# A change to a kernel

A Trainium2 kernel in raw Bass. Each change is traced through the code before it is run; then its result is given, and at the end why.

## The inputs

From the reference program:

~~~python
kernel_name = 'mk_gnn_ffn_d1_gnn_r8_eab8f3'
~~~

The reference program's inputs, by name, type and shape:

~~~text
x: float32 [12500, 256]
src: int32 [212500]
dst: int32 [212500]
L0_gnn_W1: float32 [256, 256]
L0_gnn_att_src1: float32 [1, 4, 64]
L0_gnn_att_dst1: float32 [1, 4, 64]
L0_gnn_b1: float32 [256]
L0_gnn_W2: float32 [256, 256]
L0_gnn_att_src2: float32 [1, 4, 64]
L0_gnn_att_dst2: float32 [1, 4, 64]
L0_gnn_b2: float32 [256]
L0_ffn_Wr: float32 [256, 8]
L0_ffn_br: float32 [8]
L0_ffn_W1: float32 [8, 256, 512]
L0_ffn_b1: float32 [8, 512]
L0_ffn_W2: float32 [8, 512, 256]
L0_ffn_b2: float32 [8, 256]
L0_ffn_gamma: float32 [256]
L0_ffn_beta: float32 [256]
~~~

## The kernel

This version passes the check below. Parts that the changes do not touch are left out, as marked.

~~~python
from contextlib import ExitStack
import concourse.bass as bass
from concourse import mybir
ALU = mybir.AluOpType
ACT = mybir.ActivationFunctionType
AX = mybir.AxisListType
F32 = mybir.dt.float32
BF16 = mybir.dt.bfloat16
I32 = mybir.dt.int32
P = 128
NBLK = 125
# ... lines 12 to 18 stand in the diff
LN_EPS = 1e-5
RSQRT_MAGIC = float(0x5F3759DF)
TOP_K = 2
class Chain:
# ... lines 23 to 32 stand in the diff
        for b in range(first):
            before = self.n
            body(b, b // 2, b % 2)
            per = self.n - before
        start = self.n
        if pairs:
            with self.eng.Fori(0, pairs) as i:
                for u in range(2):
                    self.base, self.n = i * (2 * per) + (start + u * per), 0
                    body(i * 2 + (first + u), i + first // 2, u)
                    assert self.n == per, (self.n, per)
        self.base, self.n = 0, start + per * 2 * pairs
        for b in range(total - last, total):
            body(b, b // 2, b % 2)
def build(nc, x, src, dst, W1, as1, ad1, b1, W2, as2, ad2, b2, Wr, br, fW1, fb1, fW2, fb2, gamma, beta, out):
    N, D = x.shape
    E, = src.shape
    C = D // HEADS
    KT = D // P
    NX, F = Wr.shape[1], fW1.shape[2]
    FT = F // P
    NB = N // NBLK
    NG = NB // GRP
    HW = D + HEADS
    HWX = D + 2 * HEADS
    GW = D + 2 * HEADS + 1
# ... lines 59 to 63 left out
    NGROUPS_ST = (T + STG - 1) // STG
# ... lines 65 to 72 left out
    tables = [dram("table1", (N, HW)), dram("table2", (N, HW))]
    x1_d = dram("x1_d", (N, D))
    xn_d = dram("xn_d", (N, D))
    xT_d = dram("xT_d", (KT, P, N))
    with ExitStack() as ctx:
        def sb(name, shape, dt=F32):
            return ctx.enter_context(nc.sbuf_tensor(name, shape, dt))
# ... lines 80 to 90 stand in the diff
        bias = [sb("bias1", [NBLK, D]), sb("bias2", [NBLK, D])]
        gamma_b, beta_b = sb("gamma_b", [NBLK, D]), sb("beta_b", [NBLK, D])
        wext = [sb("wext1", [P, KT, HWX]), sb("wext2", [P, KT, HWX])]
        wT = sb("wT", [P, KT, D])
# ... lines 95 to 97 left out
        G = [sb(f"G{q}", [P, T, GW]) for q in range(2)]
        dst_i = hid[0][:].rearrange("p n c -> p (n c)")[0:ER, 0:EC].bitcast(I32)
# ... lines 100 to 102 left out
        samp_b = G[0][:].rearrange("p t n -> p (t n)")[0:NB, 0:ER * NS]
        samp_lt = G[1][:].rearrange("p t n -> p (t n)")[0:NB, 0:ER * NS]
        first_node = sb("first_node", [NB, 1])
        st_f = sb("st_f", [NB, 8])
        st_i = sb("st_i", [NB, 1], I32)
        swin = sb("swin", [NB, SAMP], I32)
        swin_lt = sb("swin_lt", [NB, SAMP])
        starts_i = sb("starts_i", [1, NB], I32)
        xg = [sb(f"xg{q}", [NBLK, GRP, D]) for q in range(2)]
        xng = [sb(f"xng{q}", [NBLK, GRP, D]) for q in range(2)]
        stats = sb("stats", [NBLK, GRP, 6])
        mv = sb("mv", [NBLK, GRP, 2])
        rs = sb("rs", [NBLK, 6, GRP])
        rs_i = sb("rs_i", [NBLK, 2, GRP], I32)
# ... lines 117 to 130 stand in the diff
        penF = [sb(f"penF{q}", [P, HEADS, T + 1]) for q in range(2)]
        penB = [sb(f"penB{q}", [P, HEADS, T + 1]) for q in range(2)]
        whole = [sb(f"whole{q}", [P, 2, HEADS]) for q in range(2)]
        vF = sb("vF", [P, HEADS, T + 1])
        vB = sb("vB", [P, HEADS, T + 1])
        rF = sb("rF", [P, HEADS, T + 1])
        rB = sb("rB", [P, HEADS, T + 1])
        row_pen = sb("row_pen", [HEADS, 2, P])
        carF = sb("carF", [HEADS, P + 1])
        carB = sb("carB", [HEADS, P + 1])
        runmax = sb("runmax", [P, T, HEADS])
        alpha = sb("alpha", [P, T, HEADS])
        logit = sb("logit", [P, T, HEADS])
        self_s = sb("self_s", [NBLK, 8, HEADS])
        hs = sb("hs", [NBLK, D])
        num = sb("num", [NBLK, D])
        h1 = sb("h1", [NBLK, D])
        hT = [sb(f"hT{q}", [P, KT, NBLK]) for q in range(2)]
        x1 = [sb(f"x1{q}", [NBLK, D]) for q in range(2)]
# ... lines 150 to 164 left out
        wait_here = sem("wait_here")
        dve_s, act_s = sem("dve_chain"), sem("act_chain")
        s_const, s_in, s_in2, s_wT, s_wTc, s_att, s_watt, s_wext = (sem(n) for n in (
            "s_const", "s_in", "s_in2", "s_wT", "s_wTc", "s_att", "s_watt", "s_wext"))
        s_dst, s_dstf, s_pad, s_sampd, s_sampb, s_idx, s_swin, s_st, s_stT, s_starts = (sem(n) for n in (
            "s_dst", "s_dstf", "s_pad", "s_sampd", "s_sampb", "s_idx", "s_swin", "s_st", "s_stT", "s_starts"))
        x_ok = [sem(f"x_ok{q}") for q in range(2)]
        x_norm, xt_done, xt_copied, h_done, h_copied = (sem(n) for n in ("x_norm", "xt_done", "xt_copied", "h_done", "h_copied"))
        tab_st = [sem(f"tab_st{q}") for q in range(2)]
# ... lines 174 to 180 stand in the diff
                d[n] = [sem(f"{n}_l{l}_{q}") for q in range(2)]
            L.append(d)
        r_mean, r_logit, r_exp, r_sel, r_w, r_wb, r_load, r_ready, r_in, r_exp2, r_exp3, r_arg, r_arg2, r_arg3 = (sem(n) for n in (
            "r_mean", "r_logit", "r_exp", "r_sel", "r_w", "r_wb", "r_load", "r_ready", "r_in", "r_exp2", "r_exp3", "r_arg", "r_arg2", "r_arg3"))
        f_ok = [sem(f"f_ok{q}") for q in range(2)]
        f_st = [sem(f"f_st{q}") for q in range(2)]
        f_hid, f_gelu, f_out, f_read, f_done = (sem(n) for n in ("f_hid", "f_gelu", "f_out", "f_read", "f_done"))
# ... lines 188 to 193 left out
        def rsqrt(ch, eps_var, n, r, ri):
            v, y, t = r[:, 1, 0:n], r[:, 0, 0:n], r[:, 2, 0:n]
            vec = nc.vector
            ch.link(vec.tensor_scalar(v, eps_var, LN_EPS, None, ALU.add))
            ch.link(vec.tensor_scalar(ri[:, 0, 0:n], v.bitcast(I32), 1, None, ALU.logical_shift_right))
            ch.link(vec.tensor_scalar(y.bitcast(I32), ri[:, 0, 0:n], -1.0, RSQRT_MAGIC, ALU.mult, ALU.add))
            for _ in range(3):
                ch.link(vec.tensor_tensor(t, y, y, ALU.mult))
                ch.link(vec.tensor_tensor(t, t, v, ALU.mult))
                ch.link(vec.tensor_scalar(t, t, -0.5, 1.5, ALU.mult, ALU.add))
                ch.link(vec.tensor_tensor(y, y, t, ALU.mult))
        block = ctx.enter_context(nc.Block())
        @block.sync
        def _(sp):
            ch = Chain(sp, None)
            with nc.allow_non_contiguous_dma(reason="attention vectors and samples, one element a row"):
# ... lines 210 to 221 left out
                sp.dma_start(dpad[bass.ds(1, E)].rearrange("(p k) -> p k", p=ER), dst_f).then_inc(s_pad, 16)
                sp.dma_start(dpad[0:1].rearrange("(a n) -> a n", a=1), sentinel[:, 0:1]).then_inc(s_pad, 16)
                sp.dma_start(dpad[bass.ds(E + 1, 1)].rearrange("(a n) -> a n", a=1), sentinel[:, 1:2]).then_inc(s_pad, 16)
# ... lines 225 to 227 left out
            def table_group(g, half, q):
                sp.wait_ge(h_copied, g * GRP + GRP)
                sp.dma_start(tabrows[0][:, bass.ds(g * GRP, GRP), :], hout[q][:, :, 0:HW]).then_inc(tab_st[q], 16)
                if not isinstance(g, int) or g < NG - 2:
                    sp.wait_ge(x_norm, g + 1)
                    sp.dma_start(xg[q][:], xrows[:, bass.ds(g * GRP + 2 * GRP, GRP), :]).then_inc(x_ok[q], 16)
# ... lines 234 to 238 left out
            for l in range(2):
                s = L[l]
                def load_edges(b, q, s=s):
                    at = sp.value_load(starts_i[0:1, bass.ds(b, 1)], min_val=0, max_val=E - CAP)
                    sp.dma_start(src_w[q][:], src[bass.ds(at, CAP)].rearrange("(p k) -> p k", p=P)).then_inc(s["src_ok"][q], 16)
                    window = dpad[bass.ds(at, CAP)]
                    sp.dma_start(dst_w[q][:], bass.AP(window.tensor, window.offset, [[T, P], [1, T + 2]])).then_inc(s["dst_ok"][q], 16)
                def load_nodes(b, q, s=s, l=l):
                    sp.dma_start(hself[q][:], tabrows[l][:, bass.ds(b, 1), :].rearrange("p b d -> p (b d)")).then_inc(s["self_ok"][q], 16)
                    if l == 1:
                        sp.dma_start(xres[q][:], xrows[:, bass.ds(b, 1), :].rearrange("p b d -> p (b d)")).then_inc(s["xres_ok"][q], 16)
# ... lines 250 to 253 left out
                def store_block(b, q, s=s, l=l):
                    if l == 0:
                        sp.wait_ge(s["hh_copied"], b + 1)
                        sp.dma_start(tabrows[1][:, bass.ds(b, 1), :].rearrange("p b d -> p (b d)"),
                                     hout[q][:, 0, 0:HW]).then_inc(s["stored"][q], 16)
                    else:
                        sp.wait_ge(s["feat_ok"], b + 1)
                        sp.dma_start(x1rows[:, bass.ds(b, 1), :].rearrange("p b d -> p (b d)"), x1[q][:]).then_inc(s["stored"][q], 16)
                        sp.dma_start(xnrows[:, bass.ds(b, 1), :].rearrange("p b d -> p (b d)"), xn2[q][:]).then_inc(s["stored"][q], 16)
                        sp.wait_ge(s["ft_copied"], b + 1)
                        sp.dma_start(xT_d.rearrange("t p n -> p t n")[:, :, bass.ds(b * NBLK, NBLK)], hT[q][:]).then_inc(s["stored2"][q], 16)
                def agg_block(b, half, q, s=s, l=l):
                    if not (isinstance(b, int) and b >= NB - 2):
                        sp.wait_ge(s["gathered"][q], (half + 1) * (16 * T))
                        sp.wait_ge(s["onehot_ok"], b + 1)
# ... lines 269 to 281 left out
            for k in range(TOP_K):
                e = sp.value_load(sel_i[0:1, k:k + 1], min_val=0, max_val=NX - 1)
                sp.dma_start(eW1[:, k, :, :], fW1[bass.ds(e, 1), :, :].rearrange("e (t p) f -> p (e t) f", p=P)).then_inc(r_load, 16)
                sp.dma_start(eW2[:, k, :, :], fW2[bass.ds(e, 1), :, :].rearrange("e (t p) n -> p (e t) n", p=P)).then_inc(r_load, 16)
                with nc.allow_non_contiguous_dma(reason="a bias by partition"):
                    sp.dma_start(eb1[:, k, :], fb1[bass.ds(e, 1), :].rearrange("e (t p) -> p (e t)", p=P)).then_inc(r_load, 16)
                sp.dma_start(eb2[:, k, :], fb2[bass.ds(e, 1), :]).then_inc(r_load, 16)
            def load_chunk(g, q):
                sp.dma_start(fxT[q][:], xT_d.rearrange("t p n -> p t n")[:, :, bass.ds(g * CHUNK, CHUNK)]).then_inc(f_ok[q], 16)
                sp.dma_start(xng[q][:], xnrows[:, bass.ds(g * GRP, GRP), :]).then_inc(f_ok[q], 16)
                sp.dma_start(fx1[q][:], x1rows[:, bass.ds(g * GRP, GRP), :]).then_inc(f_ok[q], 16)
            for g in range(2):
                load_chunk(g, g)
            def ffn_chunk(g, half, q):
                sp.wait_ge(f_done, g + 1)
                sp.dma_start(outrows[:, bass.ds(g * GRP, GRP), :], xg[q][:]).then_inc(f_st[q], 16)
# ... lines 298 to 304 left out
        def _(pool):
            ch = Chain(pool, None)
            nc.gpsimd.memset(ident[:], 0.0).then_inc(s_const, 1)
            nc.gpsimd.iota(node_iota[:], [[1, NBLK]], base=0, channel_multiplier=0, allow_small_or_imprecise_dtypes=True).then_inc(s_const, 1)
            nc.gpsimd.iota(block_base[:], [[NBLK, NB]], base=0, channel_multiplier=0, allow_small_or_imprecise_dtypes=True).then_inc(s_const, 1)
            nc.gpsimd.iota(first_node[:], [[0, 1]], base=0, channel_multiplier=NBLK, allow_small_or_imprecise_dtypes=True).then_inc(s_const, 1)
            nc.gpsimd.iota(rt[:, 1, :], [[1, NX]], base=0, channel_multiplier=0, allow_small_or_imprecise_dtypes=True).then_inc(s_const, 1)
# ... lines 312 to 318 left out
            for l in range(2):
# ... lines 320 to 323 left out
                else:
                    for q in range(2):
                        pool.wait_ge(L[0]["stored"][q], 16 * (NB // 2))
                def gather(b, half, q, s=s, l=l):
                    pool.wait_ge(s["src_ok"][q], half * 16 + 16)
                    if not isinstance(b, int) or b >= 2:
                        pool.wait_ge(s["main_done"], b - 1)
                    elif l == 1:
                        pool.wait_ge(L[0]["main_done"], NB)
                    pool.sem_inc(wait_here, 1)
# ... lines 334 to 339 left out
        def _(pe):
            ch = Chain(pe, None)
# ... lines 342 to 382 left out
            ch.steps(NG, 2, 3, table_group)
            pe.wait_ge(s_st, 1)
            pe.transpose(p_small[0:1, 128:128 + NB], st_f[:, 4:5], ident[0:NB, 0:NB]).then_inc(s_stT, 1)
            for l in range(2):
                s = L[l]
                pe.wait_ge(h_copied, NB)
                if l == 1:
                    pe.wait_ge(L[0]["hh_copied"], NB)
                    pe.wait_ge(L[0]["epi_done"], NB)
                pe.wait_ge(s_starts, 1)
                def pre(b, q, s=s):
                    pe.wait_ge(s["onehot_done"], b + 1)
                    for gi in range(NGROUPS_ST):
                        n = b * NGROUPS_ST + gi
# ... lines 397 to 412 stand in the diff
                    f = h1 if l == 0 else xn2[q]
                    if not (isinstance(b, int) and b == 0):
                        pe.wait_ge(s["ft_copied"], b)
                    for t in range(KT):
                        m = pe.transpose(p_xt[:, t * P:t * P + NBLK], f[:, t * P:(t + 1) * P], ident[0:NBLK, 0:NBLK])
                    m.then_inc(s["ft_done"], 1)
                    if l == 0:
                        pe.wait_ge(s["ft_copied"], b + 1)
                        if not (isinstance(b, int) and b == 0):
                            pe.wait_ge(s["hh_copied"], b)
                        for t in range(KT):
                            m = pe.matmul(p_h[0:NBLK, 0:HWX], hT[q][:, t, :], wext[1][:, t, :], start=(t == 0), stop=(t == KT - 1))
                        m.then_inc(s["hh_done"], 1)
                def agg_block(b, half, q, s=s, l=l):
                    pe.wait_ge(s["ends_ok"], b + 1)
                    for i, a in enumerate((rF[:, :, T], whole[q][:, 0, :], rB[:, :, 0], whole[q][:, 1, :])):
                        m = pe.transpose(p_rows[0:HEADS, i * P:(i + 1) * P], a, ident[:])
# ... lines 430 to 445 stand in the diff
                pre(0, 0)
                ch.steps(NB, 2, 2, agg_block)
                features(NB - 1, (NB - 1) % 2)
            pe.wait_ge(r_mean, 1)
            for t in range(KT):
                m = pe.matmul(p_small[0:1, 0:NX], mean[:, t:t + 1], wr_sb[:, t, :], start=(t == 0), stop=(t == KT - 1))
            m.then_inc(r_logit, 1)
            pe.wait_ge(r_w, 1)
# ... lines 454 to 460 stand in the diff
                    c = g * (TOP_K * FT) + n
                    if not (isinstance(c, int) and c < 4):
                        pe.wait_ge(f_gelu, c - 3)
# ... lines 464 to 468 left out
                for j in range(GRP):
                    if not (isinstance(g, int) and g == 0):
                        pe.wait_ge(f_read, g * GRP + (j + 1 - GRP))
                    pe.matmul(obank[j][0:NBLK, 0:D], ones[:, 0:NBLK], eb2s[:, :], start=True, stop=False)
                    for n in range(TOP_K * FT):
                        m = pe.matmul(obank[j][0:NBLK, 0:D], hid[q][:, n, j * NBLK:(j + 1) * NBLK], eW2[:, n // FT, n % FT, :],
# ... lines 475 to 478 left out
        def _(act):
            ch = Chain(act, act_s)
            for l in range(2):
# ... lines 482 to 484 left out
                nc.scalar.copy(wT[:].rearrange("p t n -> p (t n)"), p_xt[:, 0:KT * D]).then_inc(s_wTc, 1)
# ... lines 486 to 492 left out
            def copy_x(c, k):
# ... lines 494 to 496 left out
                nc.scalar.copy(xT[k][:], xtb[k][:, 0:KT * P].rearrange("p (t n) -> p t n", t=KT)[:, :, 0:NBLK]).then_inc(xt_copied, 1)
            def table_group(g, half, q):
                for j in range(GRP):
                    c, k = g * GRP + j, j % 2
                    if not (isinstance(c, int) and c == NB - 1):
                        copy_x(c + 1, 1 - k)
                    act.wait_ge(h_done, c + 1)
                    if j == 0 and not (isinstance(g, int) and g < 2):
                        act.wait_ge(tab_st[q], half * 16)
                    nc.scalar.copy(node[0][:, bass.ds(c, 1), :].rearrange("p b n -> p (b n)"), hb[k][0:NBLK, D:HWX])
                    nc.scalar.copy(hout[q][:, j, :], hb[k][0:NBLK, 0:HWX]).then_inc(h_copied, 1)
            copy_x(0, 0)
# ... lines 509 to 521 stand in the diff
                        if not (isinstance(b, int) and b == 0):
                            act.wait_ge(s["ft_done"], b)
                        nc.scalar.activation(h1[:], num[:], ACT.Relu).then_inc(s["feat_ok"], 1)
                    act.wait_ge(s["ft_done"], b + 1)
                    if not (isinstance(b, int) and b < 2):
                        if l == 0:
                            act.wait_ge(s["hh_done"], b - 1)
                        else:
                            act.wait_ge(s["stored2"][q], half * 16)
                    elif l == 1:
                        act.wait_ge(L[0]["hh_done"], NB)
                    if l == 0:
                        nc.scalar.copy(hT[q][:], p_xt[:, 0:KT * P].rearrange("p (t n) -> p t n", t=KT)[:, :, 0:NBLK]).then_inc(s["ft_copied"], 1)
                        act.wait_ge(s["hh_done"], b + 1)
                        if not (isinstance(b, int) and b < 2):
                            act.wait_ge(s["stored"][q], half * 16)
                        elif isinstance(b, int) and b == 0:
                            act.wait_ge(tab_st[0], 16 * ((NG + 1) // 2))
                            act.wait_ge(tab_st[1], 16 * (NG // 2))
                        nc.scalar.copy(node[1][:, bass.ds(b, 1), :].rearrange("p b n -> p (b n)"), p_h[0:NBLK, D:HWX])
                        nc.scalar.copy(hout[q][:, 0, :], p_h[0:NBLK, 0:HWX]).then_inc(s["hh_copied"], 1)
                    else:
                        for t in range(KT):
# ... lines 545 to 556 stand in the diff
                        pre(b + 1, 1 - q)
                    if not (isinstance(b, int) and b == 0):
# ... lines 559 to 565 stand in the diff
                nc.scalar.activation(rt[:, 4, :], rt[:, 3, :], ACT.Exp).then_inc(done, 1)
            act.wait_ge(r_ready, 1)
            hbank = [p_st[0], p_st[1], p_expand, p_rows]
            def ffn_chunk(g, half, q):
                for n in range(TOP_K * FT):
                    c = g * (TOP_K * FT) + n
                    act.wait_ge(f_hid, c + 1)
                    if n == 0 and not (isinstance(g, int) and g < 2):
                        act.wait_ge(f_out, g * GRP - GRP)
                    nc.scalar.activation(hid[q][:, n, :], hbank[n % 4][:, 0:CHUNK], ACT.Gelu,
                                         bias=eb1[:, n // FT, n % FT:n % FT + 1]).then_inc(f_gelu, 1)
            ch.steps(NG, 2, 3, ffn_chunk)
        @block.vector
        def _(dve):
            vec = nc.vector
            ch = Chain(dve, dve_s)
            link = ch.link
# ... lines 583 to 589 left out
            dve.wait_ge(s_in, SETUP_LOADS)
            for i in range(4):
                for h in range(HEADS):
                    p0, t = (h % 2) * C, h // 2
# ... lines 594 to 599 stand in the diff
            link(vec.tensor_scalar(st_f[:, 1:2], st_f[:, 0:1], -1.0, 0.0, ALU.add, ALU.max))
            vec.tensor_copy(st_i[:], st_f[:, 1:2]).then_inc(s_idx, 1)
            dve.wait_ge(s_swin, 16)
            link(vec.tensor_scalar(swin_lt[:], swin[:], first_node[:, 0:1], None, ALU.is_lt))
            link(vec.tensor_reduce(st_f[:, 2:3], swin_lt[:], AX.X, ALU.add))
            link(vec.tensor_scalar(st_f[:, 3:4], st_f[:, 1:2], float(SAMP), st_f[:, 2:3], ALU.mult, ALU.add))
            vec.tensor_scalar(st_f[:, 4:5], st_f[:, 3:4], float(E - CAP), None, ALU.min).then_inc(s_st, 1)
            def table_group(g, half, q):
                dve.wait_ge(x_ok[q], half * 16 + 16)
                for j in range(GRP):
                    link(vec.bn_stats(stats[:, j, :], xg[q][:, j, :]))
                    dve.sem_inc(wait_here, 1)
                    link(vec.bn_aggr(mv[:, j, :], stats[:, j, :]))
                rsqrt(ch, mv[:, :, 1], GRP, rs, rs_i)
                if not (isinstance(g, int) and g < 2):
                    dve.wait_ge(xt_done, g * GRP - GRP)
                for j in range(GRP):
                    m = vec.tensor_scalar(xng[q][:, j, :], xg[q][:, j, :], mv[:, j, 0:1], rs[:, 0, j:j + 1], ALU.subtract, ALU.mult)
                m.then_inc(x_norm, 1)
            ch.steps(NG, 2, 3, table_group)
            dve.wait_ge(s_stT, 1)
            vec.tensor_copy(starts_i[:], p_small[0:1, 128:128 + NB]).then_inc(s_starts, 1)
            for t_, col in ((vF, 0), (vB, T)):
                link(vec.memset(t_[:, :, col], -BIG))
            for q in range(2):
                link(vec.memset(penF[q][:, :, 0], -BIG))
# ... lines 626 to 632 stand in the diff
                    dve.wait_ge(h_copied, NB)
# ... lines 634 to 664 stand in the diff
                    link(vec.scalar_tensor_tensor(own, own, SLOPE, own, ALU.mult, ALU.max))
                    link(vec.tensor_scalar(top, acc[:, HW:HW + HEADS], self_s[:, 5, 0:1], None, ALU.add))
                    link(vec.tensor_tensor(top, top, own, ALU.max))
                    link(vec.tensor_tensor(arg, own, top, ALU.subtract))
                    dve.sem_inc(s["sarg_ok"], 1)
# ... lines 670 to 704 stand in the diff
                    later = not (isinstance(b, int) and b == 0)
                    dve.wait_ge(s["gathered"][q], (half + 1) * (16 * T))
                    a_src = g[:, :, D:HW].rearrange("p t h -> p h t")
                    vec.tensor_copy(vF[:, :, 1:T + 1], a_src)
                    link(vec.tensor_copy(vB[:, :, 0:T], a_src))
                    def flat(a):
# ... lines 711 to 718 stand in the diff
                    dve.wait_ge(s["rows_done"], b + 1)
                    rows = p_rows[0:HEADS, :].rearrange("h (i p) -> h i p", p=P)
                    vec.tensor_copy(row_pen[:, 0, :], rows[:, 1, :])
                    link(vec.tensor_copy(row_pen[:, 1, :], rows[:, 3, :]))
# ... lines 723 to 765 stand in the diff
            dve.wait_ge(r_logit, 1)
            R = lambda i: rt[:, i, :]
            S = lambda i, k: rt[:, i, k:k + 1]
            link(vec.tensor_tensor(R(2), p_small[0:1, 0:NX], R(0), ALU.add))
            def softmax(dst_i_, src_i_, arg, done):
                link(vec.tensor_reduce(S(5, 0), R(src_i_), AX.X, ALU.max))
                vec.tensor_scalar(R(3), R(src_i_), S(5, 0), None, ALU.subtract).then_inc(arg, 1)
                dve.wait_ge(done, 1)
                link(vec.tensor_reduce(S(5, 1), R(4), AX.X, ALU.add))
                link(vec.reciprocal(S(5, 2), S(5, 1)))
                link(vec.tensor_scalar(R(dst_i_), R(4), S(5, 2), None, ALU.mult))
            softmax(6, 2, r_arg, r_exp)
            link(vec.tensor_scalar(R(7), R(6), float(N), None, ALU.mult))
# ... lines 779 to 787 left out
            for k in range(TOP_K):
                link(vec.tensor_reduce(S(15, k), R(6), AX.X, ALU.max))
                link(vec.tensor_scalar(R(11), R(6), S(15, k), None, ALU.not_equal))
                link(vec.scalar_tensor_tensor(R(12), R(11), 1024.0, R(1), ALU.mult, ALU.add))
                link(vec.tensor_reduce(S(13, k), R(12), AX.X, ALU.min))
                link(vec.tensor_scalar(R(14), R(1), S(13, k), None, ALU.is_equal))
                link(vec.scalar_tensor_tensor(R(6), R(14), -1024.0, R(6), ALU.mult, ALU.add))
# ... lines 795 to 798 left out
            link(vec.tensor_copy(wsel_b[:], p_small[:, 16:16 + TOP_K]))
            dve.wait_ge(r_load, 16 * 4 * TOP_K)
            for k in range(TOP_K):
                w = eW2[:, k, :, :].rearrange("p t n -> p (t n)")
# ... lines 803 to 809 stand in the diff
                    dve.wait_ge(f_st[q], half * 16)
                y = xg[q]
                for j in range(GRP):
                    dve.wait_ge(f_out, g * GRP + (j + 1))
                    link(vec.tensor_tensor(y[:, j, :], obank[j][0:NBLK, 0:D], xng[q][:, j, :], ALU.add))
                    dve.sem_inc(f_read, 1)
                    link(vec.bn_stats(stats[:, j, :], y[:, j, :]))
                    dve.sem_inc(wait_here, 1)
                    link(vec.bn_aggr(mv[:, j, :], stats[:, j, :]))
                rsqrt(ch, mv[:, :, 1], GRP, rs, rs_i)
                for j in range(GRP):
                    link(vec.tensor_scalar(y[:, j, :], y[:, j, :], mv[:, j, 0:1], rs[:, 0, j:j + 1], ALU.subtract, ALU.mult))
# ... lines 822 to 824 left out
                vec.tensor_tensor(y[:], y[:], fx1[q][:], ALU.add).then_inc(f_done, 1)
# ... lines 826 to 843 left out
~~~

## The check

Each version is built for the chip and then run in the instruction-level simulator with its race detector on. The run must end, and the outputs must be finite and agree with the reference within bounds. A version can fail by a data race, a semaphore race, a deadlock, NaN or inf, wrong values, a read of memory that it has not written, or a refusal by the build. The simulator fills memory that was never written with NaN and refuses most reads of bytes that still belong to an earlier tile.

## Change 1, to the kernel above

~~~diff
--- before.py
+++ after.py
@@ -12,7 +12,7 @@
 T = 18
 CAP = P * T
 HEADS = 4
-STG = 4
+STG = 8
 GRP = 4
 BIG = 1.0e30
 SLOPE = 0.2
@@ -23,10 +23,14 @@
     def __init__(self, eng, sem):
         self.eng, self.sem = eng, sem
         self.base, self.n, self.per = 0, 0, {}
-    def link(self, ins):
+    def do(self, ins):
         self.n += 1
         ins.then_inc(self.sem, 1)
-        self.eng.wait_ge(self.sem, self.base + self.n)
+        return self.n
+    def after(self, count):
+        self.eng.wait_ge(self.sem, self.base + count)
+    def link(self, ins):
+        self.after(self.do(ins))
     def steps(self, total, first, last, body):
         pairs = (total - first - last) // 2
         assert first % 2 == 0 and first >= 2 and pairs * 2 == total - first - last
@@ -80,11 +84,15 @@
         def sem(name):
             return ctx.enter_context(nc.semaphore(name))
         bank = {n: ctx.enter_context(nc.psum_tensor(n, [P, 512], F32)) for n in
-                ("p_acc", "p_st0", "p_st1", "p_expand", "p_rows", "p_xt", "p_h", "p_small")}
-        p_acc, p_expand, p_rows, p_xt, p_h, p_small = (bank[n] for n in ("p_acc", "p_expand", "p_rows", "p_xt", "p_h", "p_small"))
+                ("p_acc0", "p_acc1", "p_st0", "p_st1", "p_expand", "p_rows", "p_xt", "p_h")}
+        p_expand, p_rows, p_xt, p_h = (bank[n] for n in ("p_expand", "p_rows", "p_xt", "p_h"))
+        p_acc = [bank["p_acc0"], bank["p_acc1"]]
         p_st = [bank["p_st0"], bank["p_st1"]]
+        p_stb = [b[:, :].bitcast(BF16) for b in p_st]
+        p_small = bank["p_acc1"]
+        p_back = p_rows[:, 0:2 * HEADS]
         ident = sb("ident", [P, P])
-        zeros = sb("zeros", [P, P])
+        ident_b = sb("ident_b", [P, P], BF16)
         ones = sb("ones", [1, P])
         node_iota = sb("node_iota", [P, NBLK])
         block_base = sb("block_base", [P, NB])
@@ -117,14 +125,19 @@
         xT = [sb(f"xT{q}", [P, KT, NBLK]) for q in range(2)]
         hout = [sb(f"hout{q}", [NBLK, GRP, HWX]) for q in range(2)]
         node = [sb("node1", [NBLK, NB, 2 * HEADS]), sb("node2", [NBLK, NB, 2 * HEADS])]
+        node_parts = sb("node_parts", [NBLK, NB, 3, 2 * HEADS], BF16)
+        node_rest = sb("node_rest", [NBLK, NB, 2 * HEADS])
         src_w = [sb(f"src_w{q}", [P, T], I32) for q in range(2)]
         dst_w = [sb(f"dst_w{q}", [P, T + 2]) for q in range(2)]
         hself = [sb(f"hself{q}", [NBLK, HW]) for q in range(2)]
         xres = [sb(f"xres{q}", [NBLK, D]) for q in range(2)]
         onehot = [sb(f"onehot{q}", [P, T, NBLK]) for q in range(2)]
-        onehotT = sb("onehotT", [NBLK, T, P])
+        onehot_b = sb("onehot_b", [P, T, NBLK], BF16)
+        onehotT = sb("onehotT", [NBLK, T, P], BF16)
         node_q = [sb(f"node_q{q}", [NBLK, 2 * HEADS]) for q in range(2)]
-        dloc = sb("dloc", [P, T])
+        parts_q = [sb(f"parts_q{q}", [NBLK, 3, 2 * HEADS], BF16) for q in range(2)]
+        node_iota_b = sb("node_iota_b", [P, NBLK], BF16)
+        dloc = sb("dloc", [P, T], BF16)
         link_w = sb("link_w", [P, T + 1])
         pen = sb("pen", [P, T + 1])
         run_end = [sb(f"run_end{q}", [P, T]) for q in range(2)]
@@ -174,7 +187,7 @@
         L = []
         for l in range(2):
             d = {n: sem(f"{n}_l{l}") for n in (
-                "onehot_done", "sum_ok", "onehot_ok", "st_done", "st_copied", "expand_done", "expand_read", "whole_ok", "ends_ok", "rows_done",
+                "onehot_done", "wide_ok", "hs_ok", "sum_ok", "onehot_ok", "st_done", "st_copied", "expand_done", "expand_read", "whole_ok", "ends_ok", "rows_done",
                 "carry_ok", "back_done", "logit_ok", "exp_ok", "prod_ok", "main_done", "acc_read", "sarg_ok", "sexp_ok",
                 "feat_ok", "ft_done", "ft_copied", "hh_done", "hh_copied", "epi_done")}
             for n in ("src_ok", "dst_ok", "self_ok", "xres_ok", "gathered", "stored", "stored2"):
@@ -397,16 +410,17 @@
                         if not (isinstance(n, int) and n < 2):
                             pe.wait_ge(s["st_copied"], n - 1)
                         lo, hi = gi * STG, min(T, gi * STG + STG)
-                        bankt = p_st[(gi + q * (NGROUPS_ST % 2)) % 2]
+                        bankt = p_stb[(gi + q * (NGROUPS_ST % 2)) % 2]
                         for t in range(lo, hi):
-                            m = pe.transpose(bankt[0:NBLK, (t - lo) * P:(t - lo + 1) * P], onehot[q][:, t, :], ident[:])
+                            m = pe.transpose(bankt[0:NBLK, (t - lo) * P:(t - lo + 1) * P], onehot_b[:, t, :], ident_b[:])
                         m.then_inc(s["st_done"], 1)
                     if not (isinstance(b, int) and b == 0):
                         pe.wait_ge(s["logit_ok"], b)
                     for gi in range(NGROUPS_ST):
                         pe.wait_ge(s["st_copied"], b * NGROUPS_ST + gi + 1)
                         for t in range(gi * STG, min(T, gi * STG + STG)):
-                            m = pe.matmul(p_expand[:, t * 8:t * 8 + 8], onehotT[:, t, :], node_q[q][:, :], start=True, stop=True)
+                            for k in range(3):
+                                m = pe.matmul(p_expand[:, t * 8:t * 8 + 8], onehotT[:, t, :], parts_q[q][:, k, :], start=(k == 0), stop=(k == 2))
                     m.then_inc(s["expand_done"], 1)
                 def features(b, q, s=s, l=l):
                     pe.wait_ge(s["feat_ok"], b + 1)
@@ -430,16 +444,17 @@
                     m.then_inc(s["rows_done"], 1)
                     pe.wait_ge(s["carry_ok"], b + 1)
                     pe.sem_inc(wait_here, 1)
-                    pe.transpose(p_small[:, 0:HEADS], carF[:, 0:P], ident[0:HEADS, 0:HEADS])
-                    pe.transpose(p_small[:, HEADS:2 * HEADS], carB[:, 1:P + 1], ident[0:HEADS, 0:HEADS]).then_inc(s["back_done"], 1)
+                    pe.transpose(p_back[:, 0:HEADS], carF[:, 0:P], ident[0:HEADS, 0:HEADS])
+                    pe.transpose(p_back[:, HEADS:2 * HEADS], carB[:, 1:P + 1], ident[0:HEADS, 0:HEADS]).then_inc(s["back_done"], 1)
                     if not (isinstance(b, int) and b == NB - 1):
                         pre(b + 1, 1 - q)
-                    if not (isinstance(b, int) and b == 0):
-                        pe.wait_ge(s["acc_read"], b)
+                    if not (isinstance(b, int) and b < 2):
+                        pe.wait_ge(s["acc_read"], b - 1)
+                    pe.wait_ge(s["wide_ok"], b + 1)
                     for t in range(T):
-                        if t % 3 == 0:
-                            pe.wait_ge(s["prod_ok"], b * 6 + (t // 3 + 1))
-                        m = pe.matmul(p_acc[0:NBLK, 0:GW], onehot[q][:, t, :], G[q][:, t, :], start=(t == 0), stop=(t == T - 1))
+                        if t % 2 == 0:
+                            pe.wait_ge(s["prod_ok"], b * 9 + (t // 2 + 1))
+                        m = pe.matmul(p_acc[q][0:NBLK, 0:GW], onehot[q][:, t, :], G[q][:, t, :], start=(t == 0), stop=(t == T - 1))
                     m.then_inc(s["main_done"], 1)
                     if not (isinstance(b, int) and b == 0):
                         features(b - 1, 1 - q)
@@ -454,7 +469,7 @@
             pe.matmul(p_small[:, 16:16 + TOP_K], ones[:, :], wsel[:, :], start=True, stop=True).then_inc(r_wb, 1)
             pe.wait_ge(r_ready, 1)
             hbank = [p_st[0], p_st[1], p_expand, p_rows]
-            obank = [p_acc, p_xt, p_h, p_small]
+            obank = [p_acc[0], p_xt, p_h, p_acc[1]]
             def ffn_chunk(g, half, q):
                 pe.wait_ge(f_ok[q], half * 48 + 48)
                 for n in range(TOP_K * FT):
@@ -509,13 +524,19 @@
             ch.steps(NG, 2, 3, table_group)
             for l in range(2):
                 s = L[l]
-                def pre(b, q, s=s):
+                def pre(b, q, s=s, l=l):
+                    act.wait_ge(s["onehot_done"], b + 1)
+                    if not (isinstance(b, int) and b < 2):
+                        act.wait_ge(s["main_done"], b - 1)
+                    elif l == 1:
+                        act.wait_ge(L[0]["main_done"], NB)
                     for gi in range(NGROUPS_ST):
                         act.wait_ge(s["st_done"], b * NGROUPS_ST + gi + 1)
                         if gi == 0 and not (isinstance(b, int) and b == 0):
                             act.wait_ge(s["expand_done"], b)
                         lo, hi = gi * STG, min(T, gi * STG + STG)
-                        nc.scalar.copy(onehotT[:, lo:hi, :], p_st[(gi + q * (NGROUPS_ST % 2)) % 2][0:NBLK, 0:(hi - lo) * P].rearrange("p (t n) -> p t n", n=P)).then_inc(s["st_copied"], 1)
+                        nc.scalar.copy(onehotT[:, lo:hi, :], p_stb[(gi + q * (NGROUPS_ST % 2)) % 2][0:NBLK, 0:(hi - lo) * P].rearrange("p (t n) -> p t n", n=P)).then_inc(s["st_copied"], 1)
+                    nc.scalar.copy(onehot[q][:], onehot_b[:]).then_inc(s["wide_ok"], 1)
                 def features(b, half, q, s=s, l=l):
                     if l == 0:
                         act.wait_ge(s["sum_ok"], b + 1)
@@ -545,12 +566,17 @@
                             m = nc.scalar.activation(hT[q][:, t, :], p_xt[:, t * P:t * P + NBLK], ACT.Copy,
                                                      accum_out=colsum[:, t, bass.ds(b, 1)])
                         m.then_inc(s["ft_copied"], 1)
-                def own_exp(b, s=s):
+                def own_exp(b, half, q, s=s):
                     act.wait_ge(s["sarg_ok"], b + 1)
-                    nc.scalar.activation(self_s[:, 3, :], self_s[:, 2, :], ACT.Exp).then_inc(s["sexp_ok"], 1)
+                    ch.link(nc.scalar.activation(self_s[:, 3, :], self_s[:, 2, :], ACT.Exp))
+                    act.sem_inc(s["sexp_ok"], 1)
+                    act.wait_ge(s["self_ok"][q], half * 16 + 16)
+                    for h in range(HEADS):
+                        m = nc.scalar.activation(hs[:, h * C:(h + 1) * C], hself[q][:, h * C:(h + 1) * C], ACT.Copy, scale=self_s[:, 3, h:h + 1])
+                    m.then_inc(s["hs_ok"], 1)
                 def agg_block(b, half, q, s=s, l=l):
                     if not (isinstance(b, int) and b == 0):
-                        own_exp(b - 1)
+                        own_exp(b - 1, half - 1 + q, 1 - q)
                     act.wait_ge(s["logit_ok"], b + 1)
                     nc.scalar.activation(G[q][:, :, D:HW], logit[:], ACT.Exp).then_inc(s["exp_ok"], 1)
                     if not (isinstance(b, int) and b == NB - 1):
@@ -559,7 +585,7 @@
                         features(b - 1, half - 1 + q, 1 - q)
                 pre(0, 0)
                 ch.steps(NB, 2, 2, agg_block)
-                own_exp(NB - 1)
+                own_exp(NB - 1, (NB - 1) // 2, (NB - 1) % 2)
                 features(NB - 1, (NB - 1) // 2, (NB - 1) % 2)
             for arg, done in ((r_arg, r_exp), (r_arg2, r_exp2), (r_arg3, r_exp3)):
                 act.wait_ge(arg, 1)
@@ -594,6 +620,7 @@
                     m = vec.tensor_copy(attm[p0:p0 + C, i // 2, t, (i % 2) * HEADS + h:(i % 2) * HEADS + h + 1], att[p0:p0 + C, i, t:t + 1])
             m.then_inc(s_att, 1)
             dve.wait_ge(s_const, 6)
+            link(vec.tensor_copy(ident_b[:], ident[:]))
             dve.wait_ge(s_sampb, 16)
             link(vec.tensor_scalar(samp_lt, samp_b, first_node[:, 0:1], None, ALU.is_lt))
             link(vec.tensor_reduce(st_f[:, 0:1], samp_lt, AX.X, ALU.add))
@@ -626,7 +653,7 @@
                 link(vec.memset(penB[q][:, :, T], -BIG))
             link(vec.memset(carF[:, 0:1], -BIG))
             link(vec.memset(carB[:, P:P + 1], -BIG))
-            link(vec.memset(zeros[:], 0.0))
+            link(vec.tensor_copy(node_iota_b[:], node_iota[:]))
             for l in range(2):
                 s = L[l]
                 if l == 0:
@@ -634,31 +661,39 @@
                 else:
                     dve.wait_ge(L[0]["hh_copied"], NB)
                     dve.wait_ge(L[0]["expand_done"], NB)
+                link(vec.tensor_copy(node_parts[:, :, 0, :], node[l][:]))
+                link(vec.tensor_tensor(node_rest[:], node[l][:], node_parts[:, :, 0, :], ALU.subtract))
+                link(vec.tensor_copy(node_parts[:, :, 1, :], node_rest[:]))
+                link(vec.tensor_tensor(node_rest[:], node_rest[:], node_parts[:, :, 1, :], ALU.subtract))
+                link(vec.tensor_copy(node_parts[:, :, 2, :], node_rest[:]))
                 def pre(b, half, q, s=s, l=l):
                     dve.wait_ge(s["dst_ok"][q], half * 16 + 16)
-                    if not (isinstance(b, int) and b < 2):
-                        dve.wait_ge(s["main_done"], b - 1)
-                    elif l == 1:
-                        dve.wait_ge(L[0]["main_done"], NB)
                     d = dst_w[q]
-                    link(vec.tensor_scalar(dloc[:], d[:, 1:T + 1], block_base[:, bass.ds(b, 1)], None, ALU.subtract))
+                    c = ch.do(vec.tensor_scalar(dloc[:], d[:, 1:T + 1], block_base[:, bass.ds(b, 1)], None, ALU.subtract))
+                    c1 = ch.do(vec.tensor_tensor(link_w[:], d[:, 0:T + 1], d[:, 1:T + 2], ALU.is_equal))
                     vec.tensor_copy(node_q[q][:], node[l][:, bass.ds(b, 1), :].rearrange("p b n -> p (b n)"))
-                    link(vec.tensor_tensor(onehot[q][:], node_iota[:, :].unsqueeze(1).to_broadcast([P, T, NBLK]),
-                                           dloc[:].unsqueeze(2).to_broadcast([P, T, NBLK]), ALU.is_equal))
-                    dve.sem_inc(s["onehot_done"], 1)
-                    link(vec.tensor_tensor(link_w[:], d[:, 0:T + 1], d[:, 1:T + 2], ALU.is_equal))
+                    vec.tensor_copy(parts_q[q][:], node_parts[:, bass.ds(b, 1), :, :].rearrange("p b k n -> p (b k) n"))
+                    if not (isinstance(b, int) and b == 0):
+                        dve.wait_ge(s["wide_ok"], b)
+                        dve.wait_ge(s["st_done"], b * NGROUPS_ST)
+                    ch.after(c)
+                    vec.tensor_tensor(onehot_b[:], node_iota_b[:, :].unsqueeze(1).to_broadcast([P, T, NBLK]),
+                                      dloc[:].unsqueeze(2).to_broadcast([P, T, NBLK]), ALU.is_equal).then_inc(s["onehot_done"], 1)
                     vec.tensor_tensor(whole[q][:, 0, :], d[:, 0:1].to_broadcast([P, HEADS]), d[:, T:T + 1].to_broadcast([P, HEADS]), ALU.is_equal)
-                    vec.tensor_tensor(whole[q][:, 1, :], d[:, 1:2].to_broadcast([P, HEADS]), d[:, T + 1:T + 2].to_broadcast([P, HEADS]), ALU.is_equal)
-                    link(vec.tensor_scalar(pen[:], link_w[:], -1.0, BIG, ALU.add, ALU.mult))
+                    c2 = ch.do(vec.tensor_tensor(whole[q][:, 1, :], d[:, 1:2].to_broadcast([P, HEADS]), d[:, T + 1:T + 2].to_broadcast([P, HEADS]), ALU.is_equal))
+                    ch.after(c1)
+                    c3 = ch.do(vec.tensor_scalar(pen[:], link_w[:], -1.0, BIG, ALU.add, ALU.mult))
                     vec.tensor_scalar(run_end[q][:], link_w[:, 1:T + 1], -1.0, 1.0, ALU.mult, ALU.add)
+                    ch.after(c2)
+                    vec.tensor_scalar(whole[q][:], whole[q][:], -1.0, BIG, ALU.add, ALU.mult)
+                    ch.after(c3)
                     vec.tensor_copy(penF[q][:, :, 1:T + 1], pen[:, 0:T].unsqueeze(1).to_broadcast([P, HEADS, T]))
-                    vec.tensor_copy(penB[q][:, :, 0:T], pen[:, 1:T + 1].unsqueeze(1).to_broadcast([P, HEADS, T]))
-                    link(vec.tensor_scalar(whole[q][:], whole[q][:], -1.0, BIG, ALU.add, ALU.mult))
+                    link(vec.tensor_copy(penB[q][:, :, 0:T], pen[:, 1:T + 1].unsqueeze(1).to_broadcast([P, HEADS, T])))
                     dve.sem_inc(s["onehot_ok"], 1)
                 def own_loop(b, q, s=s):
                     dve.wait_ge(s["main_done"], b + 1)
                     nq = node_q[q]
-                    acc = p_acc[0:NBLK, :]
+                    acc = p_acc[q][0:NBLK, :]
                     own, top, arg = (self_s[:, i, :] for i in (0, 1, 2))
                     link(vec.tensor_tensor(own, nq[:, 0:HEADS], nq[:, HEADS:2 * HEADS], ALU.add))
                     link(vec.tensor_scalar(self_s[:, 5, 0:1], acc[:, GW - 1:GW], -1.0, BIG, ALU.add, ALU.mult))
@@ -670,35 +705,49 @@
                 def by_head(a):
                     return a.rearrange("p (h c) -> p h c", h=HEADS)
                 def quotient(b, half, q, s=s, l=l):
-                    acc = p_acc[0:NBLK, :]
+                    acc = p_acc[q][0:NBLK, :]
                     es, den = self_s[:, 3, :], self_s[:, 4, :]
-                    dve.wait_ge(s["self_ok"][q], half * 16 + 16)
                     dve.wait_ge(s["sexp_ok"], b + 1)
-                    link(vec.tensor_tensor(den, acc[:, D:HW], es, ALU.add))
-                    link(vec.tensor_tensor(by_head(hs[:]), by_head(hself[q][:, 0:D]), es.unsqueeze(2).to_broadcast([NBLK, HEADS, C]), ALU.mult))
+                    c = ch.do(vec.tensor_tensor(den, acc[:, D:HW], es, ALU.add))
                     if l == 0 and not (isinstance(b, int) and b == 0):
                         dve.wait_ge(s["feat_ok"], b)
-                    link(vec.tensor_tensor(num[:], hs[:], acc[:, 0:D], ALU.add))
+                    ch.after(c)
+                    c = ch.do(vec.tensor_scalar(den, den, 1e-16, None, ALU.max))
+                    dve.wait_ge(s["hs_ok"], b + 1)
+                    c1 = ch.do(vec.tensor_tensor(num[:], hs[:], acc[:, 0:D], ALU.add))
+                    ch.after(c)
+                    c = ch.do(vec.reciprocal(den, den))
+                    ch.after(c1)
                     dve.sem_inc(s["acc_read"], 1)
-                    link(vec.tensor_scalar(den, den, 1e-16, None, ALU.max))
-                    link(vec.reciprocal(den, den))
+                    ch.after(c)
                     link(vec.tensor_tensor(by_head(num[:]), by_head(num[:]), den.unsqueeze(2).to_broadcast([NBLK, HEADS, C]), ALU.mult))
-                    link(vec.tensor_tensor(num[:], num[:], bias[l][:], ALU.add))
                     if l == 0:
+                        vec.tensor_tensor(num[:], num[:], bias[l][:], ALU.add).then_inc(s["sum_ok"], 1)
                         dve.sem_inc(s["epi_done"], 1)
-                        dve.sem_inc(s["sum_ok"], 1)
                     else:
+                        link(vec.tensor_tensor(num[:], num[:], bias[l][:], ALU.add))
                         dve.wait_ge(s["xres_ok"][q], half * 16 + 16)
                         if not (isinstance(b, int) and b < 2):
                             dve.wait_ge(s["stored"][q], half * 32)
                             dve.wait_ge(s["ft_done"], b - 1)
                         link(vec.tensor_tensor(x1[q][:], num[:], xres[q][:], ALU.add))
                         dve.sem_inc(s["epi_done"], 1)
-                def norm(b, q, s=s):
-                    link(vec.bn_stats(stats[:, 0, :], x1[q][:]))
-                    dve.sem_inc(wait_here, 1)
-                    link(vec.bn_aggr(mv[:, 0, :], stats[:, 0, :]))
-                    rsqrt(ch, mv[:, 0, 1:2], 1, rs, rs_i)
+                def norm_step(i, q):
+                    v, y, t = rs[:, 1, 0:1], rs[:, 0, 0:1], rs[:, 2, 0:1]
+                    if i == 0:
+                        link(vec.bn_stats(stats[:, 0, :], x1[q][:]))
+                        dve.sem_inc(wait_here, 1)
+                        return ch.do(vec.bn_aggr(mv[:, 0, :], stats[:, 0, :]))
+                    if i == 1:
+                        return ch.do(vec.tensor_scalar(v, mv[:, 0, 1:2], LN_EPS, None, ALU.add))
+                    if i == 2:
+                        link(vec.tensor_scalar(rs_i[:, 0, 0:1], v.bitcast(I32), 1, None, ALU.logical_shift_right))
+                        return ch.do(vec.tensor_scalar(y.bitcast(I32), rs_i[:, 0, 0:1], -1.0, RSQRT_MAGIC, ALU.mult, ALU.add))
+                    if i in (3, 5, 7):
+                        return ch.do(vec.tensor_scalar(t, y, y, v, ALU.mult, ALU.mult))
+                    link(vec.tensor_scalar(t, t, -0.5, 1.5, ALU.mult, ALU.add))
+                    return ch.do(vec.tensor_scalar(y, y, t, None, ALU.mult))
+                def norm_apply(b, q, s=s):
                     vec.tensor_scalar(xn2[q][:], x1[q][:], mv[:, 0, 0:1], rs[:, 0, 0:1], ALU.subtract, ALU.mult).then_inc(s["feat_ok"], 1)
                 def agg_block(b, half, q, s=s, l=l):
                     g = G[q]
@@ -711,8 +760,8 @@
                         return a[:].rearrange("p h t -> p (h t)")
                     def scans():
                         vec.tensor_tensor_scan(flat(rF), flat(penF[q]), flat(vF), -BIG, ALU.add, ALU.max)
-                        link(vec.tensor_tensor_scan(flat(rB)[:, ::-1], flat(penB[q])[:, ::-1], flat(vB)[:, ::-1], -BIG, ALU.add, ALU.max))
-                    scans()
+                        return ch.do(vec.tensor_tensor_scan(flat(rB)[:, ::-1], flat(penB[q])[:, ::-1], flat(vB)[:, ::-1], -BIG, ALU.add, ALU.max))
+                    ch.after(scans())
                     dve.sem_inc(s["ends_ok"], 1)
                     if later:
                         own_loop(b - 1, 1 - q)
@@ -723,43 +772,52 @@
                     vec.tensor_tensor_scan(carF[:, 1:P + 1], row_pen[:, 0, :], rows[:, 0, :], -BIG, ALU.add, ALU.max)
                     link(vec.tensor_tensor_scan(carB[:, 0:P][:, ::-1], row_pen[:, 1, :][:, ::-1], rows[:, 2, :][:, ::-1], -BIG, ALU.add, ALU.max))
                     dve.sem_inc(s["carry_ok"], 1)
-                    if later:
-                        quotient(b - 1, half - 1 + q, 1 - q)
-                    dve.wait_ge(s["back_done"], b + 1)
-                    vec.tensor_copy(vF[:, :, 0], p_small[:, 0:HEADS])
-                    link(vec.tensor_copy(vB[:, :, T], p_small[:, HEADS:2 * HEADS]))
-                    scans()
-                    vec.memset(vF[:, :, 0], -BIG)
-                    vec.memset(vB[:, :, T], -BIG)
                     dve.wait_ge(s["expand_done"], b + 1)
                     spread = p_expand[:, 0:T * 8].rearrange("p (t n) -> p t n", n=8)
                     a_self, a_dst = spread[:, :, 0:HEADS], spread[:, :, HEADS:2 * HEADS]
+                    link(vec.tensor_tensor(alpha[:], g[:, :, D:HW], a_dst, ALU.add))
+                    ca = ch.do(vec.scalar_tensor_tensor(alpha[:], alpha[:], SLOPE, alpha[:], ALU.mult, ALU.max))
+                    dve.wait_ge(s["back_done"], b + 1)
+                    vec.tensor_copy(vF[:, :, 0], p_back[:, 0:HEADS])
+                    link(vec.tensor_copy(vB[:, :, T], p_back[:, HEADS:2 * HEADS]))
+                    ch.after(scans())
+                    vec.memset(vF[:, :, 0], -BIG)
+                    vec.memset(vB[:, :, T], -BIG)
                     link(vec.tensor_tensor(runmax[:], rF[:, :, 1:T + 1].rearrange("p h t -> p t h"), rB[:, :, 0:T].rearrange("p h t -> p t h"), ALU.max))
-                    link(vec.tensor_tensor(alpha[:], g[:, :, D:HW], a_dst, ALU.add))
                     link(vec.tensor_tensor(runmax[:], runmax[:], a_self, ALU.max))
-                    link(vec.scalar_tensor_tensor(alpha[:], alpha[:], SLOPE, alpha[:], ALU.mult, ALU.max))
                     link(vec.tensor_tensor(runmax[:], runmax[:], a_dst, ALU.add))
+                    ch.after(ca)
                     link(vec.scalar_tensor_tensor(runmax[:], runmax[:], SLOPE, runmax[:], ALU.mult, ALU.max))
                     link(vec.tensor_tensor(alpha[:], alpha[:], runmax[:], ALU.subtract))
                     link(vec.tensor_scalar(logit[:], alpha[:], 0.0, None, ALU.min))
                     dve.sem_inc(s["logit_ok"], 1)
                     vec.tensor_tensor(g[:, :, HW:HW + HEADS], runmax[:], run_end[q][:].unsqueeze(2).to_broadcast([P, T, HEADS]), ALU.mult)
-                    link(vec.tensor_copy(g[:, :, HW + HEADS], run_end[q][:]))
+                    vec.tensor_copy(g[:, :, HW + HEADS], run_end[q][:])
+                    if later:
+                        quotient(b - 1, half - 1 + q, 1 - q)
+                    dve.wait_ge(s["exp_ok"], b + 1)
+                    count = 0
+                    for i in range(9):
+                        t0, t1 = i * 2, i * 2 + 2
+                        hv = g[:, t0:t1, 0:D].rearrange("p t (h c) -> p t h c", h=HEADS)
+                        vec.tensor_tensor(hv, hv, g[:, t0:t1, D:HW].unsqueeze(3).to_broadcast([P, 2, HEADS, C]), ALU.mult).then_inc(s["prod_ok"], 1)
+                        if l == 1 and later:
+                            if count:
+                                ch.after(count)
+                            count = norm_step(i, 1 - q)
                     if not (isinstance(b, int) and b == NB - 1):
                         pre(b + 1, half + q, 1 - q)
-                    dve.wait_ge(s["exp_ok"], b + 1)
-                    for i in range(6):
-                        t0, t1 = i * 3, i * 3 + 3
-                        hv = g[:, t0:t1, 0:D].rearrange("p t (h c) -> p t h c", h=HEADS)
-                        vec.tensor_tensor(hv, hv, g[:, t0:t1, D:HW].unsqueeze(3).to_broadcast([P, 3, HEADS, C]), ALU.mult).then_inc(s["prod_ok"], 1)
                     if l == 1 and later:
-                        norm(b - 1, 1 - q)
+                        ch.after(count)
+                        norm_apply(b - 1, 1 - q)
                 pre(0, 0, 0)
                 ch.steps(NB, 2, 2, agg_block)
                 own_loop(NB - 1, (NB - 1) % 2)
                 quotient(NB - 1, (NB - 1) // 2, (NB - 1) % 2)
                 if l == 1:
-                    norm(NB - 1, (NB - 1) % 2)
+                    for i in range(9):
+                        ch.after(norm_step(i, (NB - 1) % 2))
+                    norm_apply(NB - 1, (NB - 1) % 2)
             dve.wait_ge(L[1]["ft_copied"], NB)
             link(vec.tensor_reduce(mean[:], colsum[:], AX.X, ALU.add))
             vec.tensor_scalar(mean[:], mean[:], 1.0 / N, None, ALU.mult).then_inc(r_mean, 1)
@@ -803,7 +861,7 @@
                 link(vec.tensor_scalar(w, w, wsel_b[:, k:k + 1], None, ALU.mult))
             link(vec.tensor_scalar(eb2s[:], eb2[:, 0, :], wsel[:, 0:1], None, ALU.mult))
             vec.scalar_tensor_tensor(eb2s[:], eb2[:, 1, :], wsel[:, 1:2], eb2s[:], ALU.mult, ALU.add).then_inc(r_ready, 1)
-            obank = [p_acc, p_xt, p_h, p_small]
+            obank = [p_acc[0], p_xt, p_h, p_acc[1]]
             def ffn_chunk(g, half, q):
                 dve.wait_ge(f_ok[q], half * 48 + 48)
                 if not (isinstance(g, int) and g < 2):
~~~

### Trace

1. Hunks in diff order.
- `STG` 4 to 8; `Chain` gains `do` and `after`.
- PSUM: `p_acc0`/`p_acc1` replace `p_acc` and `p_small`; `p_small` aliases `p_acc1`, `p_back` aliases `p_rows[:, 0:8]`, `p_stb` is a BF16 view. SBUF: `zeros` out, `ident_b` in.
- SBUF: `node_parts`, `node_rest`, `onehot_b`, `parts_q`, `node_iota_b`; `onehotT` and `dloc` become BF16.
- Semaphores `wide_ok`, `hs_ok`.
- PE: bf16 transposes, three expand matmuls, `p_back`, `p_acc[q]`, `acc_read >= b-1`, nine `prod_ok` steps; `obank`.
- ACT: widens `onehot_b` into `onehot[q]`; `own_exp` also makes `hs`.
- DVE: node splitting, looser `pre`, reordered `quotient`, `norm_step` woven into the products, `pre(b+1)` after the products.

2. Group sizes. `NGROUPS_ST` = (18+7)//8 = 3: tiles 0-7, 8-15, 16-17. Eight tiles of 128 bf16 are 2048 bytes, exactly one bank. The bank index `(gi + q*1) % 2` gives 0,1,0 for b=0 and 1,0,1 for b=1, so it alternates with n. PE at n waits `st_copied >= n-1`, so copy n-2 is complete. The Trainium skill's PSUM page warns that 2-byte transposes write paired half-words; runs of 128 at even starts are whole aligned words. Each transpose clears `has_written` bits, but nothing accumulates in these banks during the two layers.

3. Chain counts. `do` returns `self.n` and `after` adds the same `base`. Does any count cross a body? `count`, `c`, `c1`, `c2`, `c3`, `ca` are all used in the body that made them. Body b=1 sets `per` with `later` true, as in every loop trip, so the assert holds. On ACT, b=0 links nothing and b=1 links once, so per=1; the last `own_exp` has base 0.

4. `onehot_b` is a single buffer. The DVE write for b waits `wide_ok >= b` and `st_done >= 3b`. At b=1 these are 1 and 3: widening 0 and all three groups of block 0 are done. At layer 1, b=0 has no such wait, but `own_loop(NB-1)` waited `main_done >= NB`, and PE passed `wide_ok >= NB` and every transpose before it. Closed.

5. `onehot[q]` is now written by ACT. ACT waits `onehot_done >= b+1` and `main_done >= b-1`, so the reader of block b-2 is finished; layer 1 waits `L[0]["main_done"]` NB. PE reads after `wide_ok >= b+1`. `onehotT` is rewritten only after `expand_done >= b`.

6. DVE `pre` hazards. `dloc` is read after `ch.after(c)`, `link_w` by `pen` after c1, `whole` in place after c2, and `pen` by `penF` after c3. `run_end` is unlinked, but the linked `penB` follows it in the VectorE FIFO before `onehot_ok`. `dst_w` readers all precede `onehot_ok`, the signal SP waits on. `parts_q` precedes the `onehot_b` instruction that increments `onehot_done`; its old reader, two blocks back, finished before the `expand_done` already waited on.

7. Precision. Local node numbers 0..124 are exact in bf16. Integers from 125 up to 256 are also exact, and larger ones cannot round down into the range; negatives stay negative. Three bf16 parts carry about 24 bits, and each t group is k=0 start, then two adds, with no other group opening in the bank between them. Expansion remains close to fp32.

8. `p_acc` double buffering. Main(b) waits `acc_read >= b-1`, meaning quotient(b-2) has read the same bank. For b=2 that is 1. Quotient increments after `ch.after(c1)`; the `den` read is earlier still. `quotient(b-1)` reads bank 1-q while main(b) writes bank q, so there is no collision. Layer 1 starts behind `epi_done` NB, whose bare `sem_inc` follows the acc reads' wait; the unlinked bias add does not touch PSUM.

9. `p_small` on `p_acc1`. Start positions are copied out before `s_starts`, which PE waits on before the layers. Router matmuls follow `r_mean`, after all quotients. The `wsel_b` copy is linked before `r_ready`, and only then does PE use `obank[3]`. Lines that define `hb` and `xtb` are left out, so nothing is concluded about them.

10. `p_back` overlaps `rows` 0. Could PE overwrite it too soon? All four row reads are linked before `carry_ok`, and PE waits `carry_ok >= b+1`. The next row transposes wait `ends_ok >= b+2`, issued by DVE after it copied `p_back` under a link. Closed in both directions.

11. ACT `own_exp`. `self_s[:,3]` is linked before its use as a per-partition `scale`, which the skill's ScalarE page allows as a pointer operand. `self_ok` trips: b=2,q=0 passes half 0, queue 1, wait 16; b=3,q=1 passes half 1, queue 0, wait 32. Correct for blocks 1 and 2. The old `hs` reader is waited on through c1 before the next `sarg_ok`. The reload wait for `hself` is partly left out; `acc_read`, `sum_ok` and `epi_done` all now follow `hs_ok`.

12. Products. Nine pairs cover 18 tiles; PE waits `b*9 + t//2 + 1`: block 0 ends at 9, block 1 starts at 10. The unlinked writes of `g[:, :, HW:]` precede the products on the same FIFO, so the first `prod_ok` covers them. The shape `[P, 2, HEADS, C]` matches.

13. `norm_step`. Steps 3,5,7 form y·y·v; 4,6,8 correct and multiply: three iterations as in `rsqrt`. Each waits for the previous `count`, and `norm_apply` waits for the ninth. Both pointer scalars are F32. `xn2` reuse is covered by `stored` and `ft_done >= b-1` in quotient.

14. Deadlock. In block b DVE goes `ends_ok`, own_loop(b-1) on main(b-1), `carry_ok`, expand (made in PE `pre(b)`), `logit_ok`, quotient, exp, products, `pre(b+1)`. PE sits in `pre(b+1)` on `onehot_done >= b+2`, needing only those. DVE `pre(b+1)` needs `wide_ok >= b+1` and `st_done >= 3(b+1)`, produced by the previous `pre(b)`. ACT `pre(b+1)` needs `main_done >= b`, already done. Main(b) then needs finished products; layer 1 features(b-1) follows `norm_apply`. No cycle.

15. Space: -512 -4608 -36 +4500 +256 +96 +250 = -54 bytes, plus 80 bytes for each of NB blocks (`node_parts` 48, `node_rest` 32). NB is at most 128 because it is a partition count, so growth stays near 10 KiB; the total cannot be formed. PSUM stays at eight banks.

16. Every traced hazard closed. The riskiest new access is the reuse of `p_rows` as `p_back`, closed by `pe.wait_ge(s["carry_ok"], b + 1)` and the next `ends_ok`. Remaining doubt is the SBUF total and the left-out bank definitions. A pass is forecast.

Verdict before the run: it passes the check (chance of passing: 82 in 100).

### Result

The version passed the check.

## Why change 1 passed

A near version failed with a data race:

~~~text
PsumBankConflict: PSUM bank conflict (core 0): PE WRITE(p_expand) and the earlier DVE READ(p_expand) both use PSUM bank 4, partitions 0-31, and nothing orders them: the earlier instruction is DVE instruction #742 and engine PE is only synchronized with DVE instructions through #741.
Prior Instruction I-5370 : DVE TensorTensor wait:S[expand_done_l0]>=1 out=[dt.float32@alpha_set:[[72, 128], [1, 72]]] in=[dt.float32@G0_set+256:[[4770, 128], [265, 18], [1, 4]], dt.float32@p_expand_set+4:[[512, 128], [8, 18], [1, 4]]] op=AluOpType.add  update:S[dve_chain]++1
[cut]
~~~

From that version to this one:

~~~diff
--- before.py
+++ after.py
@@ -91,5 +91,5 @@
         p_stb = [b[:, :].bitcast(BF16) for b in p_st]
         p_small = bank["p_acc1"]
-        p_back = p_expand[:, 256:256 + 2 * HEADS]
+        p_back = p_rows[:, 0:2 * HEADS]
         ident = sb("ident", [P, P])
         ident_b = sb("ident_b", [P, P], BF16)
~~~

The riskiest place is the bank that receives the carried maxima. After `carry_ok`, PE issues the two `p_back` transposes. DVE meanwhile goes on to `link(vec.tensor_tensor(alpha[:], g[:, :, D:HW], a_dst, ALU.add))`, which reads `p_expand` before it waits for `back_done`. No semaphore orders these two.

`p_back = p_rows[:, 0:2 * HEADS]` keeps them in different banks. DVE's last reads of `p_rows` before `carry_ok` are the two carry scans. The second is linked and the first precedes it on the in-order VectorE queue, so PE's `pe.wait_ge(s["carry_ok"], b + 1)` covers both. The next row transposes wait for the next `ends_ok`, which DVE signals after its `p_back` copies.

The near version put `p_back` at `p_expand[:, 256:256 + 2 * HEADS]`. Its message names the DVE read #742, the alpha add with `expand_done_l0` at least 1, and says PE is synchronized only through #741. The PE writer's text is cut; it is likely a `p_back` transpose. The columns are disjoint: the expansion uses 0 to 143. The rule, from the message and the Trainium skill's PSUM page, is that a PE write and a DVE read need order per bank and partition quadrant, not per address.

On a chip. No chip run of this version is shown, and a pass in the simulator leaves that open.

The trace in hindsight. The forecast was right. Step 10 decided it: it asked whether PE could overwrite `p_rows` too soon and closed both directions with `carry_ok` and `ends_ok`. It did not set out the race with the early `p_expand` read that this placement avoids.

Step 10 is false in "All four row reads are linked before `carry_ok`": two are linked, the second `row_pen` copy and the `carB` scan; the first `row_pen` copy and the `carF` scan are covered by queue order.

The pass settles, for the simulator, the doubts over the SBUF total and the left-out bank definitions. Steps 9, 11 and 15 noted left-out lines or an unformed total. The recount of step 15 gives -54 bytes plus 80 per block, as stated.

To carry over. When a small PSUM result moves into a shared bank, or a read of a bank moves earlier, list every access of the other engine to that whole bank between the semaphores, because disjoint columns do not protect it.
